# A change to a kernel

A Trainium2 kernel in raw Bass. Each change is traced through the code before it is run; then its result is given, and at the end why.

## The inputs

From the reference program:

~~~python
kernel_name = 'mk_adaln_ffn_d1_seqx_r4_7d5846'
~~~

The reference program's inputs, by name, type and shape:

~~~text
x: float32 [64, 64, 1024]
cond_128: float32 [64, 128]
L0_cond_W0: float32 [128, 128]
L0_cond_b0: float32 [128]
L0_cond_W1: float32 [128, 128]
L0_cond_b1: float32 [128]
L0_cond_W2: float32 [128, 8]
L0_cond_b2: float32 [8]
L0_cond_weight: float32 [8, 64, 64, 1]
L0_cond_bias_k: float32 [8, 64]
L0_ffn_weight: float32 [1024, 1024]
L0_ffn_bias: float32 [1024]
L0_ffn_lora_A: float32 [3, 16, 1024]
L0_ffn_lora_B: float32 [3, 1024, 16]
L0_ffn_lora_start_indices: int32 [4]
~~~

## The kernel

This version passes the check below. Parts that the changes do not touch are left out, as marked.

~~~python
from contextlib import ExitStack
import concourse.bass as bass
from concourse import mybir
BATCH = 64
CHAN = 64
HID = 1024
EMB = 128
NMIX = 8
NLORA = 3
RANK = 16
P = 128
SLOTS = P // CHAN
TILES = BATCH // SLOTS
PAIRS = TILES // 2
KC = HID // P
LR = NLORA * RANK
COLS = HID + LR
HK = KC // 2
HC = COLS // 2
PART = HC // 2
NPART = 2
XC = HK * P
A_AT = HC - LR
B11, B21, T2, T3, T1, B22, T4 = range(7)
NOPS = 7
# ... lines 26 to 28 left out
PLACE = {"A11": 0, "S1": 0, "A12": 1, "S4": 1, "S2": 2, "S3": 3, "A22": 4}
# ... lines 30 to 32 left out
FIRST_X = ((0, 0), (1, 0), (0, 1), (1, 1))
FIRST_PLACE = {(0, 0): 0, (0, 1): 1, (1, 1): 2, (1, 0): 3}
PLAIN = [(i, j, n) for n in range(2) for j in range(2) for i in range(2)]
B_BLOCKS = [(0, 0), (1, 0), (0, 1), (1, 1)]
PIECE_KC = 2
PIECES = [(b, c) for b in B_BLOCKS for c in range(0, HK, PIECE_KC)]
QUADS = ("11", "21", "12", "22")
HALF = 512
NH = HID // HALF
HALVES = [slice(h * HALF, (h + 1) * HALF) for h in range(NH)]
WARM = (20, 5, 5, 15)
SR = SLOTS * RANK
GROUPS = 3
LOW_T = SR
NCASE = NLORA + 1
MISC = GROUPS * SR
SUM_ROWS = GROUPS
BIAS = MISC + SLOTS * SUM_ROWS
UP_ROWS = BIAS + 2
TM_ROWS = BIAS - MISC
UP_DMAS = SLOTS * (GROUPS + 1) + 1
UP_W = LR * HID // P
BIAS_W = HID // P
FILL_W = RANK * HID // P
CONST_PARTS = {"batch_of_row": TILES, "slots": GROUPS * SLOTS, "parity": SLOTS, "batches": BATCH}
REP = P // NMIX
OSET = REP // SLOTS
OG = CHAN // OSET
COND_PARTS = {"cond": BATCH, "w0": P, "w1": P, "w2": NMIX, "b0": 1, "b1": 1}
WN = HID // P
WN_PLACES = 4
def adaln_ffn(nc, x, x_t, cond_pack, b2, mixw, bias_k, wa, up_b, b_rows, w_rows, a_rows, starts, consts, out):
# ... lines 65 to 70 left out
    up_dram = nc.dram_tensor("up_scratch", [GROUPS, NCASE * RANK, HID], F32, kind="Internal").ap()
    ws_dram = nc.dram_tensor("ws_scratch", [SUM_ROWS, NCASE, HID], F32, kind="Internal").ap()
    tm_dram = nc.dram_tensor("tm_scratch", [TM_ROWS, BATCH, CHAN], F32, kind="Internal").ap()
    bias_dram = nc.dram_tensor("bias_scratch", [2, HID], F32, kind="Internal").ap()
    ctx = ExitStack()
    with ctx:
        def sb(name, shape, dt=F32):
            return ctx.enter_context(nc.sbuf_tensor(name, shape, dt))
        def slab(name, size):
            sb(name, [P, size // 4])
            return nc.sbuf_base - size
        def at(name, shape, place, dt=F32):
            return nc.alloc_sbuf_tensor_at(name, shape, dt, offset=place)
        def ps(name, shape):
            return ctx.enter_context(nc.psum_tensor(name, shape, F32))
        def sem(name):
            return ctx.enter_context(nc.semaphore(name))
        wa_hi = sb("wa_hi", [P, NOPS, HK, HC], F32R)
        w_place = slab("w_slab", NOPS * HK * HC * 4)
        wa_lo = at("wa_lo", [P, NOPS, HK, HC], w_place, F32R)
# ... lines 91 to 101 stand in the diff
        cond_part, pos = {}, 0
        for name, width in COND_PARTS.items():
            cond_part[name] = cond_all[:, pos:pos + width]
            pos += width
        h1 = at("h1", [P, BATCH], u_place + 1344)
        h2 = at("h2", [P, BATCH], u_place + 1600)
        tm_sb = at("tm_sb", [BATCH, TM_ROWS, CHAN], u_place)
        att_rep = at("att_rep", [BATCH, REP, NMIX], u_place + 2048)
        att_diag = at("att_diag", [P, OSET, TILES], u_place + 2560)
        att_t = at("att_t", [NMIX, BATCH], u_place + 3584)
        bias_k_sb = at("bias_k_sb", [NMIX, CHAN], u_place + 3840)
        agg_b_hi = at("agg_b_hi", [BATCH, CHAN], u_place + 4096, F32R)
        agg_b_lo = at("agg_b_lo", [BATCH, CHAN], u_place + 4352)
# ... lines 115 to 131 stand in the diff
        p_sum = sb("p_sum", [P, RANK])
        b_cols = sb("b_cols", [P, WN, LR])
        b_red = sb("b_red", [P, WN, NLORA])
        ws_col = sb("ws_col", [P, NCASE, WN])
        ws_hi = sb("ws_hi", [NCASE * WN, P], F32R)
        ws_lo = sb("ws_lo", [NCASE * WN, P], F32R)
        a_sum = sb("a_sum", [LR, 1])
        a_rep = sb("a_rep", [LR, P])
# ... lines 140 to 162 left out
        case_i = sb("case_i", [P, BATCH], I32)
        group_a = ps("group_a", [P, NPART, HALF])
# ... lines 165 to 168 left out
        acc_a, acc_x = group_a[:, :, 0:PART], group_x[:, :, 0:PART]
        cond_ps = t_ps
        mix_ps = [spare_ps, *out_ps, spare_ps]
        abc_ps = out_ps[0][:, 0:LR]
        ws_ps = out_ps[1][0:NCASE * WN, 0:P]
# ... lines 174 to 179 stand in the diff
        cond_in = sem("cond_in")
        b2_in = sem("b2_in")
# ... lines 182 to 185 left out
        up_raw_in = sem("up_raw_in")
        b_cols_in = sem("b_cols_in")
        up_out = sem("up_out")
        ws_out = sem("ws_out")
        tm_out = sem("tm_out")
# ... lines 191 to 193 left out
        up_in = [sem(f"up_in{i}") for i in range(2)]
# ... lines 195 to 202 left out
        blk_cleared = sem("blk_cleared")
# ... lines 204 to 221 left out
        bounds_ready = sem("bounds_ready")
        masks_ready = sem("masks_ready")
# ... lines 224 to 230 stand in the diff
        abc_summed = sem("abc_summed")
        b_scaled = sem("b_scaled")
# ... lines 233 to 238 left out
        up_lo_ready = sem("up_lo_ready")
        x0_hi = sem("x0_hi")
        x0_lo = sem("x0_lo")
        w_hi_ready = sem("w_hi_ready")
        w_lo_ready = sem("w_lo_ready")
        w_sum_ready = sem("w_sum_ready")
        t_op_hi = [sem(f"t_op_hi{k}") for k in range(NOPS)]
        t_op_lo = [sem(f"t_op_lo{k}") for k in range(NOPS)]
        plain_done = sem("plain_done")
        xs_hi_ready = {name: sem(f"xs_hi_{name}") for name in PLACE}
        xs_lo_ready = {name: sem(f"xs_lo_{name}") for name in PLACE}
# ... lines 250 to 257 left out
        c21_made = sem("c21_made")
# ... lines 259 to 269 left out
        half_done = sem("half_done")
# ... lines 271 to 273 left out
        LAST = PAIRS - 1
        def is_pair(q, n):
            return isinstance(q, int) and q == n
# ... lines 277 to 281 left out
        def prod_by(q, name, part=NPART - 1):
# ... lines 283 to 289 left out
        def half_by(q, i, h):
            return q * 4 + (2 * i + h + 1)
# ... lines 292 to 295 left out
        def x_half(i, j):
            return raw[:, i, j * XC:(j + 1) * XC]
# ... lines 298 to 301 left out
        def _(sp):
# ... lines 303 to 305 left out
            def load_w(n):
                (j, half), c = PIECES[n]
                sp.dma_start(w_raw[:, RAW[j, half], c:c + PIECE_KC, :], wa[B_BLOCKS.index((j, half))][:, c:c + PIECE_KC, :]).then_inc(w_in[n], 16)
            def load_wn(n):
                place = n % WN_PLACES
                if n >= WN_PLACES:
                    sp.wait_ge(wn_summed, n - WN_PLACES + 1)
                if n == 0:
                    sp.dma_start(wn_sb[0:LR, 0, :], a_rows).then_inc(wn_in[0], 16)
                else:
                    sp.dma_start(wn_sb[:, place, :], w_rows[n - 1]).then_inc(wn_in[place], 16)
            def load_blk(j, i):
# ... lines 318 to 323 stand in the diff
                    for g in range(GROUPS):
                        lo = g * SR + slot * RANK
                        sp.dma_start(b_sel[lo:lo + RANK, i, :].bitcast(F32),
                                     up_dram[g, bass.ds(case * RANK, RANK), :]).then_inc(up_in[i], 16)
                    lo = MISC + slot * SUM_ROWS
                    sp.dma_start(b_sel[lo:lo + SUM_ROWS, i, :].bitcast(F32),
                                 ws_dram[:, bass.ds(case, 1), :].rearrange("g c o -> (g c) o")).then_inc(up_in[i], 16)
                sp.dma_start(t_parts[MISC:BIAS, i, :].bitcast(F32),
# ... lines 332 to 337 stand in the diff
            load_w(1)
            load_first(1)
            sp.dma_start(b2_sb[:], b2.to_broadcast([BATCH, NMIX])).then_inc(b2_in, 16)
            load_first(2)
            load_first(3)
            load_w(2)
            load_w(3)
# ... lines 345 to 362 stand in the diff
                rows = up_dram[g, :, :].rearrange("c o -> (c o)")
                sp.dma_start(rows[RANK * HID:].rearrange("(p f) -> p f", p=P), part[:, 0:UP_W].bitcast(F32)).then_inc(up_out, 16)
# ... lines 365 to 397 stand in the diff
            def reload_blk(q):
                sp.wait_ge(t_mixed, q * 2)
# ... lines 400 to 428 stand in the diff
                    sp.dma_start(out[TILES - 2 + i][:, HALVES[h]], xo[:, i, HALVES[h]]).then_inc(stored[i], 16)
            for i in range(2):
                sp.wait_ge(stored[i], 16 * (LAST + NH))
# ... lines 432 to 448 left out
        def _(act):
            def x_first_high(k):
                i, j = FIRST_X[k]
                act.wait_ge(x_first_in[k], 16)
                act.activation(xs[:, FIRST_PLACE[i, j], 0, :], x_half(i, j), ACT.Copy).then_inc(x0_hi, 1)
            def w_high(n):
                b, c = PIECES[n]
                act.wait_ge(w_in[n], 16)
# ... lines 457 to 468 stand in the diff
            def z_high(name, source):
                act.activation(quad(z_hi, name), source, ACT.Copy).then_inc(z_hi_ready[name], 1)
            def copy_p1(q):
                act.wait_ge(prods, prod_by(q, "P1"))
                if not is_pair(q, 1):
# ... lines 474 to 476 left out
            def z11_high(q):
                act.wait_ge(c11_made, q)
                act.wait_ge(half_done, half_by(q - 1, 0, 1))
                z_high("11", u[:, 1, :, :])
            def z12_high(q):
                act.wait_ge(c12_made, q)
                z_high("12", u[:, 0, :, :])
            def z22_high(q):
                act.wait_ge(c22_made, q)
                act.wait_ge(half_done, half_by(q - 1, 1, 1))
# ... lines 487 to 492 stand in the diff
                    act.wait_ge(half_done, half_by(q - 1, i, 1))
                act.wait_ge(blk_in[i], (q + 1) * 16 * SLOTS)
                act.activation(blk_hi[:, i, :], blk_f[:, i, :], ACT.Copy).then_inc(blk_hi_ready, 1)
            def t_high(q, i):
                act.wait_ge(t_mixed, tile_by(q, i))
                act.activation(t_parts[0:MISC, i, :], tile_ps[i][0:MISC, 0:P], ACT.Copy).then_inc(t_hi_ready, 1)
            def evict_mix(n):
# ... lines 500 to 506 stand in the diff
                if n == 0:
                    act.activation(wn_sb[0:LR, 0, :], wn_sb[0:LR, 0, :], ACT.Copy, accum_out=a_sum[:, 0:1]).then_inc(wn_summed, 1)
                else:
                    act.activation(wn_sb[:, place, :], wn_sb[:, place, :], ACT.Copy, accum_out=ws_col[:, 0, n - 1:n]).then_inc(wn_summed, 1)
            def tm_rows():
# ... lines 512 to 514 left out
                for n in range(SLOTS):
                    own, pos = const["parity"][0:BATCH, n:n + 1], n * SUM_ROWS
# ... lines 517 to 520 left out
            def plain_high(name, group, done):
                act.wait_ge(plain_done, done)
                z_high(name, group)
# ... lines 524 to 541 left out
            act.activation(att_t[:], cond_ps[0:NMIX, 192:192 + BATCH], ACT.Copy).then_inc(att_t_ready, 1)
            act.wait_ge(up_raw_in, 16)
            act.activation(up_hi[:], up_raw[:], ACT.Copy).then_inc(up_hi_ready, 1)
            w_high(4)
# ... lines 546 to 623 stand in the diff
            dve.memset(warm[:], 0.0).then_inc(warm_ready, 1)
            def x_first_low(k):
                i, j = FIRST_X[k]
                place = FIRST_PLACE[i, j]
                dve.wait_ge(x0_hi, k + 1)
                dve.tensor_tensor(xs[:, place, 1, :], x_half(i, j), xs[:, place, 0, :].bitcast(F32), ALU.subtract).then_inc(x0_lo, 1)
            def w_low(n):
                b, c = PIECES[n]
                part, k = (wa_hi, T3) if b == (0, 1) else (wa_lo, HI[b])
                dve.wait_ge(w_hi_ready, n + 1)
                dve.tensor_tensor(part[:, k, c:c + PIECE_KC, :], w_raw[:, RAW[b], c:c + PIECE_KC, :],
                                  wa_hi[:, HI[b], c:c + PIECE_KC, :].bitcast(F32), ALU.subtract).then_inc(w_lo_ready, 1)
            def w_sum(dst, a, b, before):
                if before:
                    dve.wait_ge(w_sum_ready, before)
# ... lines 639 to 648 stand in the diff
                    dve.tensor_tensor(x_half(1, 0), x_half(0, 0), x_half(1, 0), ALU.subtract).then_inc(s_made, 1)
                elif name == "S2":
                    dve.wait_ge(s_made, sum_by(q, "S3"))
                    dve.wait_ge(xs_lo_ready["A11"], q)
                    dve.tensor_tensor(x_half(0, 0), s1_raw[:], x_half(0, 0), ALU.subtract).then_inc(s_made, 1)
# ... lines 654 to 657 left out
            def left_low(q, name):
                place = PLACE[name]
                dve.wait_ge(xs_hi_ready[name], q)
                dve.tensor_tensor(xs[:, place, 1, :], left_raw(name), xs[:, place, 0, :].bitcast(F32),
                                  ALU.subtract).then_inc(xs_lo_ready[name], 1)
            def make_c11(q):
                dve.wait_ge(prods, prod_by(q, "P2"))
                dve.wait_ge(p1_copied, q)
                if not is_pair(q, 1):
                    dve.wait_ge(z_lo_ready["22"], q)
                dve.tensor_tensor(u[:, 1, :, :], acc_x, u[:, 0, :, :], ALU.add).then_inc(c11_made, 1)
            def make_u2(q):
                dve.wait_ge(prods, prod_by(q, "P6"))
                dve.wait_ge(c11_made, q)
                dve.tensor_tensor(u[:, 0, :, :], acc_a, u[:, 0, :, :], ALU.add).then_inc(u2_made, 1)
            def make_u3(q):
                dve.wait_ge(prods, prod_by(q, "P7"))
                dve.wait_ge(u2_made, q)
# ... lines 676 to 685 stand in the diff
                dve.wait_ge(prods, prod_by(q, "P3"))
                dve.wait_ge(u4_made, q)
                dve.tensor_tensor(u[:, 0, :, :], acc_x, u[:, 0, :, :], ALU.add).then_inc(c12_made, 1)
            def make_c21(q, part):
                dve.wait_ge(prods, prod_by(q, "P4", part))
                dve.tensor_tensor(u[:, 2, part, :], acc_a[:, part, :], u[:, 2, part, :], ALU.add).then_inc(c21_made, 1)
            def z_low(q, name, source):
                dve.wait_ge(z_hi_ready[name], q + 1)
                dve.tensor_tensor(quad(z_lo, name), source, quad(z_hi, name).bitcast(F32), ALU.subtract).then_inc(z_lo_ready[name], 1)
            def p_chain(q, i, order, source):
# ... lines 696 to 705 left out
            def blk_low(q, i):
                dve.wait_ge(blk_hi_ready, blk_by(q, i))
                dve.tensor_tensor(blk_lo[:, i, :], blk_f[:, i, :], blk_hi[:, i, :].bitcast(F32), ALU.subtract).then_inc(blk_lo_ready, 1)
            def t_low(q, i):
                dve.wait_ge(t_hi_ready, tile_by(q, i))
                low = slice(LOW_T, LOW_T + SR)
                dve.tensor_tensor(t_parts[low, i, :], tile_ps[i][low, 0:P], t_parts[low, i, :].bitcast(F32),
                                  ALU.subtract).then_inc(t_lo_ready, 1)
            def add_x(q, i, h):
# ... lines 715 to 725 stand in the diff
                dve.tensor_copy(starts_f[:], starts_i[:]).then_inc(starts_ready, 1)
                dve.wait_ge(starts_ready, 1)
# ... lines 728 to 734 left out
            def number_cases():
                batch = const["batches"]
                dve.tensor_scalar(case_f[:], batch, starts_f[:, 1:2], None, ALU.is_ge).then_inc(case_summed, 1)
                for n in range(2, NCASE):
                    dve.wait_ge(case_summed, n - 1)
                    dve.scalar_tensor_tensor(out=case_f[:], in0=batch, scalar=starts_f[:, n:n + 1], in1=case_f[:],
                                             op0=ALU.is_ge, op1=ALU.add).then_inc(case_summed, 1)
                dve.wait_ge(case_summed, NLORA)
                dve.tensor_copy(case_i[:], case_f[:]).then_inc(case_ready, 1)
# ... lines 744 to 775 left out
            for b in range(SLOTS):
                rows, groups = slice(b * CHAN, (b + 1) * CHAN), slice(b * OSET, (b + 1) * OSET)
                own = cond_ps[rows, 192:192 + BATCH].rearrange("p (t b) -> p b t", b=SLOTS)[:, b, :]
# ... lines 779 to 786 left out
            w_sum(T1, T3, T1, 0)
            dve.wait_ge(agg_b_hi_ready, 1)
# ... lines 789 to 823 stand in the diff
            def p_22(q):
                dve.wait_ge(c22_made, q)
                p_chain(q, 1, 0, u[:, 1, 1, PART - LR:PART])
# ... lines 827 to 904 stand in the diff
                for _ in range(n):
                    pe.matmul(spare_ps[:, 0:P], idle[:], idle[:], start=True, stop=True)
# ... lines 907 to 917 left out
            def plain(n):
                i, j, half = PLAIN[n]
                group = (group_a, group_x)[i]
                place = FIRST_PLACE[i, j]
# ... lines 922 to 926 left out
                lo = wa_hi[:, T3, :, :] if block_of == (0, 1) else wa_lo[:, HI[block_of], :, :]
                for c in range(HK):
                    if i == 0 and c % PIECE_KC == 0:
                        pe.wait_ge(w_lo_ready, PIECES.index((block_of, c)) + 1)
                    own = slice(c * P, (c + 1) * P)
                    for part in range(NPART):
                        cols = slice(part * PART, (part + 1) * PART)
                        for k, (x_part, w_part) in enumerate(((0, hi), (0, lo), (1, hi))):
                            mm = pe.matmul(group[:, part, 0:PART], xs[:, place, x_part, own], w_part[:, c, cols],
                                           start=(j == 0 and c == 0 and k == 0), stop=(j == 1 and c == HK - 1 and k == 2))
                mm.then_inc(plain_done, 1)
            def product(q, name, part):
                group = group_x if name in ("P2", "P7", "P3") else group_a
                left, op = LEFT[name], RIGHT[name]
                place = PLACE[left]
# ... lines 942 to 951 left out
                elif name == "P1":
                    pe.wait_ge(c21_made, q * NPART + (part + 1 - 2 * NPART) if part < NPART - 1 else (q - 1) * NPART)
                elif part == 0:
                    before = {"P2": (c12_made, q - 1), "P6": (p1_copied, q), "P7": (c11_made, q), "P5": (u2_made, q),
                              "P3": (u3_made, q), "P4": (c22_made, q)}[name]
                    pe.wait_ge(*before)
# ... lines 958 to 965 stand in the diff
                for name in names:
                    for part in range(NPART):
                        product(q, name, part)
            def mix_p(q, i):
                pe.wait_ge(p_ready[i], q + 1)
# ... lines 971 to 977 stand in the diff
            def mix_z(q, i, h):
# ... lines 979 to 1000 left out
            def mixing(n):
                if n == 0:
# ... lines 1003 to 1009 stand in the diff
                                   att_diag[:].rearrange("p o t -> p (o t)"), start=True, stop=True)
                mm.then_inc(mix_summed, 1)
# ... lines 1012 to 1022 left out
            plain(3)
            mixing(3)
# ... lines 1025 to 1063 stand in the diff
    from concourse.bass_utils import run_bass_kernel_spmd
    def layout(a, shape, axes):
# ... lines 1066 to 1102 left out
~~~

## The check

Each version is built for the chip and then run in the instruction-level simulator with its race detector on. The run must end, and the outputs must be finite and agree with the reference within bounds. A version can fail by a data race, a semaphore race, a deadlock, NaN or inf, wrong values, a read of memory that it has not written, or a refusal by the build. The simulator fills memory that was never written with NaN and refuses most reads of bytes that still belong to an earlier tile.

## Change 1, to the kernel above

~~~diff
--- before.py
+++ after.py
@@ -91,11 +91,17 @@
         w_raw = at("w_raw", [P, NOPS, HK, HC], w_place)
         RAW = {(0, 0): T1, (1, 0): T4, (0, 1): T3, (1, 1): T2}
         HI = {(0, 0): B11, (1, 0): B21, (0, 1): T4, (1, 1): B22}
+        def op_hi(k):
+            return wa_lo[:, T2, :, :] if k == T4 else wa_hi[:, k, :, :]
+        def op_lo(k):
+            return wa_hi[:, T4, :, :] if k == T2 else wa_lo[:, k, :, :]
         x_place = slab("x_slab", NPLACE * 2 * XC * 4)
         xs = at("xs", [P, NPLACE, 2, XC], x_place, F32R)
         mixw_sb = at("mixw_sb", [P, OG, SLOTS, CHAN], x_place + 4 * 2 * XC * 4)
         raw = sb("raw", [P, 2, HID])
-        s1_raw = sb("s1_raw", [P, XC])
+        s1_place = slab("s1_slab", XC * 4)
+        s1_raw = at("s1_raw", [P, XC], s1_place)
+        up_raw = at("up_raw", [P, UP_W + BIAS_W], s1_place)
         u_place = slab("u_slab", 3 * HC * 4)
         u = at("u", [P, 3, NPART, PART], u_place)
         cond_all = at("cond_all", [P, sum(COND_PARTS.values())], u_place)
@@ -115,17 +121,17 @@
         z_place = slab("z_slab", 2 * 2 * COLS * 4)
         z_hi = at("z_hi", [P, 2, COLS], z_place, F32R)
         z_lo = at("z_lo", [P, 2, COLS], z_place + 2 * COLS * 4, F32R)
-        up_raw = at("up_raw", [P, UP_W + BIAS_W], z_place)
-        up_hi = at("up_hi", [P, UP_W + BIAS_W], z_place + 1568, F32R)
-        up_lo = at("up_lo", [P, UP_W + BIAS_W], z_place + 3136, F32R)
         io_place = slab("io_slab", 2 * 2 * HID * 4)
         xo = at("xo", [P, 2, HID], io_place)
         b_sel = at("b_sel", [P, 2, HID], io_place + 2 * HID * 4, F32R)
         wn_sb = at("wn_sb", [P, WN_PLACES, HID], io_place)
         mix = sb("mix", [P, TILES, CHAN])
         blk_f = sb("blk_f", [P, 2, P])
-        blk_hi = sb("blk_hi", [P, 2, P], F32R)
-        blk_lo = sb("blk_lo", [P, 2, P], F32R)
+        blk_place = slab("blk_slab", 2 * 2 * P * 4)
+        blk_hi = at("blk_hi", [P, 2, P], blk_place, F32R)
+        blk_lo = at("blk_lo", [P, 2, P], blk_place + 2 * P * 4, F32R)
+        up_hi = at("up_hi", [P, UP_W + BIAS_W], blk_place, F32R)
+        up_lo = sb("up_lo", [P, UP_W + BIAS_W], F32R)
         t_parts = sb("t_parts", [P, 2, P], F32R)
         p_sel = sb("p_sel", [P, 2, MISC])
         p_own = sb("p_own", [P, NLORA, RANK])
@@ -174,6 +180,7 @@
         tile_ps = [t_ps, spare_ps]
         x_first_in = [sem(f"x_first_in{k}") for k in range(4)]
         raw_in = sem("raw_in")
+        raw12_in = sem("raw12_in")
         x_in = [sem(f"x_in{i}") for i in range(2)]
         w_in = [sem(f"w_in{n}") for n in range(len(PIECES))]
         wn_in = [sem(f"wn_in{n}") for n in range(WN_PLACES)]
@@ -224,7 +231,7 @@
         case_summed = sem("case_summed")
         case_ready = sem("case_ready")
         mix_summed = sem("mix_summed")
-        mix_ready = [sem(f"mix_ready{n}") for n in range(2)]
+        mix_ready = sem("mix_ready")
         wn_summed = sem("wn_summed")
         a_summed = sem("a_summed")
         a_rep_ready = sem("a_rep_ready")
@@ -318,6 +325,21 @@
                 for b in range(SLOTS):
                     own = slice(b * CHAN, (b + 1) * CHAN)
                     sp.dma_start(blk_f[own, i, own], mix[own, j, :]).then_inc(blk_in[i], 16)
+            def fill_b(j, i):
+                for slot in range(SLOTS):
+                    case = sp.value_load(case_i[0:1, bass.ds(j * SLOTS + slot, 1)], min_val=0, max_val=NCASE - 1)
+                    for g in range(GROUPS):
+                        lo = g * SR + slot * RANK
+                        sp.dma_start(b_sel[lo:lo + RANK, i, :].bitcast(F32),
+                                     up_dram[g, bass.ds(case * RANK, RANK), :]).then_inc(up_in[i], 16)
+                sp.dma_start(t_parts[MISC:BIAS, i, :].bitcast(F32),
+                             tm_dram.rearrange("n b c -> n (b c)")[:, bass.ts(j, P)]).then_inc(up_in[i], 16)
+            def fill_ws(j, i):
+                for slot in range(SLOTS):
+                    case = sp.value_load(case_i[0:1, bass.ds(j * SLOTS + slot, 1)], min_val=0, max_val=NCASE - 1)
+                    lo = MISC + slot * SUM_ROWS
+                    sp.dma_start(b_sel[lo:lo + SUM_ROWS, i, :].bitcast(F32),
+                                 ws_dram[:, bass.ds(case, 1), :].rearrange("g c o -> (g c) o")).then_inc(up_in[i], 16)
             def fill_up(j, i):
                 for slot in range(SLOTS):
                     case = sp.value_load(case_i[0:1, bass.ds(j * SLOTS + slot, 1)], min_val=0, max_val=NCASE - 1)
@@ -332,6 +354,11 @@
                              tm_dram.rearrange("n b c -> n (b c)")[:, bass.ts(j, P)]).then_inc(up_in[i], 16)
             def load_x(j, i):
                 sp.dma_start(xo[:, i, :], x[j]).then_inc(x_in[i], 16)
+            def load_raw(q):
+                sp.dma_start(x_half(0, 0), x_t[q][:, 0, 0:XC]).then_inc(raw_in, 16)
+                sp.dma_start(raw[:, 1, :], x_t[q][:, 1, :]).then_inc(raw_in, 16)
+            def load_raw12(q):
+                sp.dma_start(x_half(0, 1), x_t[q][:, 0, XC:]).then_inc(raw12_in, 16)
             sp.dma_start(cond_all[:], cond_pack).then_inc(cond_in, 16)
             load_first(0)
             load_w(0)
@@ -345,18 +372,21 @@
             sp.dma_start(bias_k_sb[:], bias_k).then_inc(bias_k_in, 16)
             sp.dma_start(const_all[:], consts).then_inc(const_in, 16)
             sp.dma_start(starts_i[:], starts.to_broadcast([P, NLORA + 1])).then_inc(starts_in, 16)
+            sp.dma_start(up_raw[:], up_b).then_inc(up_raw_in, 16)
+            load_w(4)
+            load_w(5)
             sp.wait_ge(mixw_cleared, 1)
             for b in range(SLOTS):
                 sp.dma_start(mixw_sb[b * CHAN:(b + 1) * CHAN, :, b, :], mixw).then_inc(mixw_in, 16)
-            sp.dma_start(up_raw[:], up_b).then_inc(up_raw_in, 16)
-            for n in range(4, len(PIECES)):
-                load_w(n)
+            load_w(6)
+            load_w(7)
             load_wn(0)
+            load_wn(1)
+            sp.wait_ge(x0_lo, len(FIRST_X))
+            load_raw(1)
+            load_raw12(1)
+            load_wn(2)
             sp.dma_start(b_cols[:], b_rows).then_inc(b_cols_in, 16)
-            sp.wait_ge(x0_lo, len(FIRST_X))
-            sp.dma_start(raw[:], x_t[1]).then_inc(raw_in, 16)
-            for n in range(1, WN_PLACES):
-                load_wn(n)
             sp.wait_ge(up_hi_ready, 1)
             sp.wait_ge(up_lo_ready, 1)
             for g, part in enumerate((up_hi, up_hi, up_lo)):
@@ -365,33 +395,35 @@
                 sp.dma_start(rows[0:RANK * HID].rearrange("(p f) -> p f", p=P), part[:, 0:FILL_W].bitcast(F32)).then_inc(up_out, 16)
             for n, part in enumerate((up_hi, up_lo)):
                 sp.dma_start(bias_dram[n, :].rearrange("(p f) -> p f", p=P), part[:, UP_W:].bitcast(F32)).then_inc(up_out, 16)
-            for n in range(WN_PLACES, WN + 1):
-                load_wn(n)
+            load_wn(3)
             sp.wait_ge(ones_made, 1)
             for i in range(2):
                 sp.dma_start(t_parts[BIAS:UP_ROWS, i, :].bitcast(F32), ones[:, i * P:(i + 1) * P]).then_inc(ones_in, 16)
+            sp.wait_ge(blk_cleared, 1)
+            sp.wait_ge(mix_ready, OG // 2)
+            for i in range(2):
+                load_blk(i, i)
             sp.wait_ge(tm_ready, 2 * SLOTS)
             sp.dma_start(tm_dram.rearrange("n b c -> b n c"), tm_sb[:]).then_inc(tm_out, 16)
-            sp.wait_ge(blk_cleared, 1)
-            for n in range(2):
-                sp.wait_ge(mix_ready[n], 2)
-            for i in range(2):
-                load_blk(i, i)
-            sp.wait_ge(wn_summed, WN + 1)
-            for i in range(2):
-                load_x(i, i)
+            for n in range(WN_PLACES, WN + 1):
+                load_wn(n)
+            sp.wait_ge(wn_summed, WN)
             sp.wait_ge(up_out, 16 * (2 * GROUPS + 2))
+            sp.wait_ge(tm_out, 16)
+            sp.wait_ge(case_ready, 1)
             for i in range(2):
                 sp.dma_start(b_sel[BIAS:UP_ROWS, i, :].bitcast(F32), bias_dram).then_inc(bias_in, 16)
+                fill_b(i, i)
             sp.wait_ge(ws_hi_ready, 1)
             sp.wait_ge(ws_lo_ready, 1)
             for g, part in enumerate((ws_hi, ws_hi, ws_lo)):
                 sp.dma_start(ws_dram[g, :, :].rearrange("c (b o) -> (c b) o", o=P), part[:].bitcast(F32)).then_inc(ws_out, 16)
-            sp.wait_ge(case_ready, 1)
-            sp.wait_ge(tm_out, 16)
+            sp.wait_ge(wn_summed, WN + 1)
+            for i in range(2):
+                load_x(i, i)
             sp.wait_ge(ws_out, 16 * SUM_ROWS)
             for i in range(2):
-                fill_up(i, i)
+                fill_ws(i, i)
             def store(q, i):
                 sp.wait_ge(half_added, half_by(q, i, 1))
                 sp.dma_start(out[q * 2 + i], xo[:, i, :]).then_inc(stored[i], 16)
@@ -400,29 +432,33 @@
                 sp.wait_ge(blk_lo_ready, q * 2)
                 for i in range(2):
                     load_blk(q * 2 + i, i)
-            def load_raw(q):
-                sp.wait_ge(xs_lo_ready["S4"], q - 1)
-                sp.wait_ge(xs_lo_ready["A22"], q - 1)
-                sp.dma_start(raw[:], x_t[q]).then_inc(raw_in, 16)
             def refill(q, i):
                 sp.wait_ge(half_done, half_by(q - 1, i, 1))
                 fill_up(q * 2 + i, i)
             def reload_x(q, i):
                 sp.wait_ge(stored[i], q * 16)
                 load_x(q * 2 + i, i)
+            def second_tile(q):
+                reload_x(q, 1)
+                refill(q, 1)
             def body(q):
+                if not is_pair(q, 1):
+                    store(q - 2, 1)
+                if not is_pair(q, LAST):
+                    sp.wait_ge(xs_lo_ready["A22"], q)
+                    load_raw(q + 1)
+                if not is_pair(q, 1):
+                    second_tile(q - 1)
+                if not is_pair(q, LAST):
+                    sp.wait_ge(xs_lo_ready["S4"], q)
+                    load_raw12(q + 1)
                 reload_blk(q)
-                if is_pair(q, 1):
-                    load_raw(q + 1)
                 refill(q, 0)
                 store(q - 1, 0)
-                if not is_pair(q, 1) and not is_pair(q, LAST):
-                    load_raw(q + 1)
                 reload_x(q, 0)
-                refill(q, 1)
-                store(q - 1, 1)
-                reload_x(q, 1)
             all_pairs(sp, body)
+            store(LAST - 1, 1)
+            second_tile(LAST)
             for i in range(2):
                 for h in range(NH):
                     sp.wait_ge(half_added, half_by(LAST, i, h))
@@ -457,12 +493,14 @@
                 act.activation(wa_hi[:, HI[b], c:c + PIECE_KC, :], w_raw[:, RAW[b], c:c + PIECE_KC, :], ACT.Copy).then_inc(w_hi_ready, 1)
             def t_op_high(k, made):
                 act.wait_ge(w_sum_ready, made)
-                act.activation(wa_hi[:, k, :, :], w_raw[:, k, :, :], ACT.Copy).then_inc(t_op_hi[k], 1)
+                act.activation(op_hi(k), w_raw[:, k, :, :], ACT.Copy).then_inc(t_op_hi[k], 1)
             def left_high(q, name, free):
                 if name in SUMS:
                     act.wait_ge(s_made, sum_by(q, name))
+                elif name == "A12":
+                    act.wait_ge(raw12_in, q * 16)
                 else:
-                    act.wait_ge(raw_in, q * 16)
+                    act.wait_ge(raw_in, q * 32)
                 if free is not None:
                     act.wait_ge(prods, prod_by(*free))
                 act.activation(xs[:, PLACE[name], 0, :], left_raw(name), ACT.Copy).then_inc(xs_hi_ready[name], 1)
@@ -487,6 +525,7 @@
                 z_high("22", u[:, 1, :, :])
             def z21_high(q):
                 act.wait_ge(c21_made, q * NPART)
+                act.wait_ge(half_done, half_by(q - 1, 1, 1))
                 z_high("21", u[:, 2, :, :])
             def blk_high(q, i):
                 if not is_pair(q, 0):
@@ -500,7 +539,7 @@
                 act.wait_ge(mix_summed, n + 1)
                 lo = n * 2 * OSET
                 act.activation(mix[:, :, lo:lo + 2 * OSET].rearrange("p t o -> p o t"),
-                               mix_ps[n][:].rearrange("p (o t) -> p o t", t=TILES), ACT.Copy).then_inc(mix_ready[0], 1)
+                               mix_ps[n][:].rearrange("p (o t) -> p o t", t=TILES), ACT.Copy).then_inc(mix_ready, 1)
             def sum_wn(n):
                 place = n % WN_PLACES
                 act.wait_ge(wn_in[place], 16 * (n // WN_PLACES + 1))
@@ -546,78 +585,73 @@
             w_high(5)
             act.wait_ge(agg_b_summed, 1)
             act.activation(agg_b_hi[:], cond_ps[0:BATCH, 0:CHAN], ACT.Copy).then_inc(agg_b_hi_ready, 1)
-            act.wait_ge(up_out, 16 * (2 * GROUPS + 2))
             plain_high("11", acc_a, 3)
-            evict_mix(0)
-            plain_high("21", acc_x, 4)
+            for n in range(3):
+                evict_mix(n)
             w_high(6)
             w_high(7)
-            evict_mix(2)
+            plain_high("21", acc_x, 4)
+            evict_mix(3)
             tm_rows()
             sum_wn(0)
-            t_op_high(T1, 1)
+            sum_wn(1)
+            sum_wn(2)
             act.wait_ge(plain_done, 5)
             left_high(1, "A11", None)
-            sum_wn(1)
+            act.wait_ge(plain_done, 6)
             t_op_high(T2, 3)
-            act.wait_ge(plain_done, 6)
-            t_op_high(T3, 2)
-            sum_wn(2)
             plain_high("12", acc_a, 7)
             left_high(1, "A12", None)
             sum_wn(3)
             plain_high("22", acc_x, 8)
             left_high(1, "S2", None)
+            t_op_high(T3, 2)
             left_high(1, "S3", None)
-            sum_wn(4)
+            act.wait_ge(up_out, 16 * (2 * GROUPS + 2))
             for i in range(2):
                 blk_high(0, i)
-            t_op_high(T4, 4)
-            for n in range(5, WN + 1):
-                sum_wn(n)
             def body(q):
                 more = not is_pair(q, LAST)
                 if is_pair(q, 1):
                     act.wait_ge(tm_out, 16)
                     copy_p1(q)
+                    for i in (1, 0):
+                        t_high(0, i)
+                    t_op_high(T1, 1)
                     left_high(q, "S1", (q, "P1"))
-                    t_high(0, 1)
+                    sum_wn(4)
                     left_high(q, "S4", (q, "P2"))
-                    t_high(0, 0)
+                    for n in range(5, WN + 1):
+                        sum_wn(n)
+                    t_op_high(T4, 4)
                     left_high(q, "A22", None)
                     act.wait_ge(ws_turned, 1)
                     act.activation(ws_hi[:], ws_ps, ACT.Copy).then_inc(ws_hi_ready, 1)
-                    z11_high(q)
-                    blk_high(q, 0)
                 else:
+                    z21_high(q - 1)
                     left_high(q, "A22", (q - 1, "P4"))
-                    z21_high(q - 1)
+                    z22_high(q - 1)
+                    blk_high(q - 1, 1)
                     copy_p1(q)
+                    for i in (1, 0):
+                        t_high(q - 1, i)
                     left_high(q, "S1", (q, "P1"))
-                    blk_high(q, 0)
                     left_high(q, "S4", (q, "P2"))
-                    z11_high(q)
-                    blk_high(q, 1)
+                z11_high(q)
+                blk_high(q, 0)
                 if more:
                     left_high(q + 1, "S3", (q, "P7"))
                     left_high(q + 1, "A11", (q, "P5"))
-                if is_pair(q, 1):
-                    z22_high(q)
-                    if more:
-                        left_high(q + 1, "A12", (q, "P3"))
-                    blk_high(q, 1)
-                    t_high(q, 1)
-                else:
-                    z22_high(q)
-                    if more:
-                        left_high(q + 1, "A12", (q, "P3"))
-                    t_high(q, 1)
+                    left_high(q + 1, "A12", (q, "P3"))
                 z12_high(q)
-                t_high(q, 0)
                 if more:
                     left_high(q + 1, "S2", (q, "P6"))
             all_pairs(act, body)
             z21_high(LAST)
+            z22_high(LAST)
+            blk_high(LAST, 1)
+            for i in (1, 0):
+                t_high(LAST, i)
         @block.vector
         def _(dve):
             dve.memset(idle[:], 0.0).then_inc(idle_ready, 1)
@@ -639,10 +673,12 @@
                 dve.tensor_tensor(w_raw[:, dst, :, :], w_raw[:, a, :, :], w_raw[:, b, :, :], ALU.subtract).then_inc(w_sum_ready, 1)
             def t_op_low(k):
                 dve.wait_ge(t_op_hi[k], 1)
-                dve.tensor_tensor(wa_lo[:, k, :, :], w_raw[:, k, :, :], wa_hi[:, k, :, :].bitcast(F32), ALU.subtract).then_inc(t_op_lo[k], 1)
+                dve.tensor_tensor(op_lo(k), w_raw[:, k, :, :], op_hi(k).bitcast(F32), ALU.subtract).then_inc(t_op_lo[k], 1)
             def left_sum(q, name):
                 if name == "S1":
-                    dve.wait_ge(raw_in, q * 16)
+                    dve.wait_ge(raw_in, q * 32)
+                    if not is_pair(q, 1):
+                        dve.wait_ge(xs_lo_ready["S1"], q - 1)
                     dve.tensor_tensor(s1_raw[:], x_half(1, 0), x_half(1, 1), ALU.add).then_inc(s_made, 1)
                 elif name == "S3":
                     dve.wait_ge(s_made, sum_by(q, "S1"))
@@ -676,10 +712,11 @@
                 if not is_pair(q, 1):
                     dve.wait_ge(z_lo_ready["21"], q)
                 dve.tensor_tensor(u[:, 2, :, :], acc_x, u[:, 0, :, :], ALU.add).then_inc(u3_made, 1)
-            def make_u4_c22(q):
+            def make_u4(q):
                 dve.wait_ge(prods, prod_by(q, "P5"))
                 dve.wait_ge(u3_made, q)
                 dve.tensor_tensor(u[:, 0, :, :], acc_a, u[:, 0, :, :], ALU.add).then_inc(u4_made, 1)
+            def make_c22(q):
                 dve.wait_ge(z_lo_ready["11"], q + 1)
                 dve.tensor_tensor(u[:, 1, :, :], acc_a, u[:, 2, :, :], ALU.add).then_inc(c22_made, 1)
             def make_c12(q):
@@ -715,11 +752,6 @@
                 dve.wait_ge(x_in[i], (q + 1) * 16)
                 dve.wait_ge(half_done, half_by(q, i, h))
                 dve.tensor_tensor(xo[:, i, HALVES[h]], out_ps[h][:], xo[:, i, HALVES[h]], ALU.add).then_inc(half_added, 1)
-            def evict_mix(n):
-                dve.wait_ge(mix_summed, n + 1)
-                lo = n * 2 * OSET
-                dve.tensor_copy(mix[:, :, lo:lo + 2 * OSET].rearrange("p t o -> p o t"),
-                                mix_ps[n][:].rearrange("p (o t) -> p o t", t=TILES)).then_inc(mix_ready[1], 1)
             def make_masks():
                 dve.wait_ge(starts_in, 16)
                 dve.wait_ge(const_in, 16)
@@ -789,35 +821,31 @@
             dve.tensor_tensor(agg_b_lo[:], cond_ps[0:BATCH, 0:CHAN], agg_b_hi[:].bitcast(F32),
                               ALU.subtract).then_inc(agg_b_lo_ready, 1)
             z_low(0, "11", acc_a)
-            evict_mix(1)
-            z_low(0, "21", acc_x)
-            number_cases()
             w_low(6)
             w_low(7)
+            z_low(0, "21", acc_x)
             w_sum(T3, T2, T3, 1)
             w_sum(T2, T2, T1, 2)
-            evict_mix(3)
+            number_cases()
+            dve.wait_ge(wn_summed, 1)
+            dve.tensor_copy(a_rep[:], a_sum[:, 0:1].to_broadcast([LR, P])).then_inc(a_rep_ready, 1)
             left_low(1, "A11")
+            z_low(0, "12", acc_a)
+            dve.wait_ge(masks_ready, NLORA)
+            p_chain(0, 0, 0, group_a[:, 1, PART - LR:PART])
+            dve.wait_ge(up_lo_ready, 1)
             left_sum(1, "S1")
             left_sum(1, "S3")
             left_sum(1, "S2")
-            z_low(0, "12", acc_a)
-            dve.wait_ge(masks_ready, NLORA)
-            p_chain(0, 0, 0, group_a[:, 1, PART - LR:PART])
-            w_sum(T4, T4, T2, 3)
-            left_low(1, "A12")
             z_low(0, "22", acc_x)
             p_chain(0, 1, 1, group_x[:, 1, PART - LR:PART])
-            left_sum(1, "S4")
-            dve.wait_ge(w_sum_ready, 4)
+            left_low(1, "A12")
             t_op_low(T2)
             left_low(1, "S2")
+            t_op_low(T3)
+            left_low(1, "S3")
             for i in range(2):
                 blk_low(0, i)
-            left_low(1, "S3")
-            t_op_low(T3)
-            dve.wait_ge(wn_summed, 1)
-            dve.tensor_copy(a_rep[:], a_sum[:, 0:1].to_broadcast([LR, P])).then_inc(a_rep_ready, 1)
             def p_12(q):
                 dve.wait_ge(c12_made, q)
                 p_chain(q, 0, 1, u[:, 0, 1, PART - LR:PART])
@@ -827,78 +855,91 @@
             def body(q):
                 more = not is_pair(q, LAST)
                 if is_pair(q, 1):
+                    for i in (1, 0):
+                        t_low(0, i)
                     t_op_low(T1)
                     left_low(q, "S1")
-                    t_low(0, 1)
                     make_c11(q)
-                    t_low(0, 0)
+                    w_sum(T4, T4, T2, 3)
+                    left_sum(q, "S4")
                     left_low(q, "S4")
+                    make_u2(q)
                     sum_cases()
-                    make_u2(q)
+                    make_u3(q)
+                    make_u4(q)
+                    t_op_low(T4)
                     left_low(q, "A22")
-                    t_op_low(T4)
-                    make_u3(q)
                     dve.wait_ge(ws_hi_ready, 1)
                     dve.tensor_tensor(ws_lo[:], ws_ps, ws_hi[:].bitcast(F32), ALU.subtract).then_inc(ws_lo_ready, 1)
+                    make_c12(q)
                     left_sum(q + 1, "S1")
                     left_sum(q + 1, "S3")
                     left_low(q + 1, "S3")
-                    add_x(0, 0, 0)
-                    add_x(0, 0, 1)
+                    left_low(q + 1, "A11")
+                    for h in range(NH):
+                        add_x(0, 0, h)
                     z_low(q, "11", u[:, 1, :, :])
+                    make_c22(q)
+                    add_x(0, 1, 0)
+                    p_22(q)
+                    add_x(0, 1, 1)
                     blk_low(q, 0)
-                    make_u4_c22(q)
-                    p_22(q)
+                    p_12(q)
+                    left_sum(q + 1, "S2")
+                    left_low(q + 1, "A12")
+                    make_c21(q, 0)
+                    make_c21(q, 1)
+                    z_low(q, "12", u[:, 0, :, :])
+                    left_low(q + 1, "S2")
+                    left_sum(q + 1, "S4")
+                    return
+                z_low(q - 1, "21", u[:, 2, :, :])
+                left_low(q, "A22")
+                z_low(q - 1, "22", u[:, 1, :, :])
+                blk_low(q - 1, 1)
+                for i in (1, 0):
+                    t_low(q - 1, i)
+                left_low(q, "S1")
+                make_c11(q)
+                left_low(q, "S4")
+                add_x(q - 1, 0, 0)
+                if more:
+                    left_sum(q + 1, "S1")
+                    left_sum(q + 1, "S3")
+                make_u2(q)
+                add_x(q - 1, 0, 1)
+                z_low(q, "11", u[:, 1, :, :])
+                blk_low(q, 0)
+                make_u3(q)
+                if more:
+                    left_low(q + 1, "S3")
+                add_x(q - 1, 1, 0)
+                make_u4(q)
+                make_c22(q)
+                p_22(q)
+                if more:
                     left_low(q + 1, "A11")
                     left_sum(q + 1, "S2")
-                    add_x(0, 1, 0)
-                    make_c12(q)
-                    p_12(q)
-                    add_x(0, 1, 1)
-                    z_low(q, "22", u[:, 1, :, :])
-                    blk_low(q, 1)
-                else:
-                    add_x(q - 1, 0, 0)
-                    z_low(q - 1, "21", u[:, 2, :, :])
-                    left_low(q, "A22")
-                    left_low(q, "S1")
-                    add_x(q - 1, 0, 1)
-                    blk_low(q, 0)
-                    make_c11(q)
-                    left_low(q, "S4")
-                    add_x(q - 1, 1, 0)
-                    z_low(q, "11", u[:, 1, :, :])
-                    make_u2(q)
-                    add_x(q - 1, 1, 1)
-                    blk_low(q, 1)
-                    make_u3(q)
-                    if more:
-                        left_sum(q + 1, "S1")
-                        left_sum(q + 1, "S3")
-                        left_low(q + 1, "S3")
-                    make_u4_c22(q)
-                    p_22(q)
-                    if more:
-                        left_low(q + 1, "A11")
-                        left_sum(q + 1, "S2")
-                    make_c12(q)
-                    p_12(q)
-                    z_low(q, "22", u[:, 1, :, :])
-                t_low(q, 1)
-                t_low(q, 0)
+                make_c12(q)
+                p_12(q)
                 make_c21(q, 0)
+                if more:
+                    left_low(q + 1, "A12")
                 make_c21(q, 1)
                 z_low(q, "12", u[:, 0, :, :])
                 if more:
-                    left_low(q + 1, "A12")
                     left_low(q + 1, "S2")
                     left_sum(q + 1, "S4")
+                add_x(q - 1, 1, 1)
             all_pairs(dve, body)
-            add_x(LAST, 0, 0)
             z_low(LAST, "21", u[:, 2, :, :])
-            add_x(LAST, 0, 1)
-            for h in range(NH):
-                add_x(LAST, 1, h)
+            z_low(LAST, "22", u[:, 1, :, :])
+            blk_low(LAST, 1)
+            for i in (1, 0):
+                t_low(LAST, i)
+            for i in range(2):
+                for h in range(NH):
+                    add_x(LAST, i, h)
         @block.tensor
         def _(pe):
             def keep_warm(n):
@@ -958,8 +999,8 @@
                 cols = slice(part * PART, (part + 1) * PART)
                 for c in range(HK):
                     own = slice(c * P, (c + 1) * P)
-                    for k, (x_part, w_part) in enumerate(((0, wa_hi), (0, wa_lo), (1, wa_hi))):
-                        mm = pe.matmul(group[:, part, 0:PART], xs[:, place, x_part, own], w_part[:, op, c, cols],
+                    for k, (x_part, w_part) in enumerate(((0, op_hi(op)), (0, op_lo(op)), (1, op_hi(op)))):
+                        mm = pe.matmul(group[:, part, 0:PART], xs[:, place, x_part, own], w_part[:, c, cols],
                                        start=(c == 0 and k == 0), stop=(c == HK - 1 and k == 2))
                 mm.then_inc(prods, 1)
             def products(q, *names):
@@ -971,7 +1012,7 @@
                 pe.wait_ge(blk_in[i], (q + 1) * 16 * SLOTS)
                 if is_pair(q, 0):
                     pe.wait_ge(agg_b_lo_ready, 1)
-                    pe.wait_ge(mix_ready[1], 2)
+                    pe.wait_ge(mix_ready, OG // 2)
                 else:
                     pe.wait_ge(t_lo_ready, tile_by(q - 1, i))
                 pe.matmul(tile_ps[i][0:MISC, 0:P], p_sel[:, i, :], blk_f[:, i, :], start=True, stop=True).then_inc(t_mixed, 1)
@@ -1003,7 +1044,7 @@
                     pe.wait_ge(mixw_in, 16 * SLOTS)
                     pe.wait_ge(diag_ready, SLOTS)
                 if n == 3:
-                    pe.wait_ge(mix_ready[0], 1)
+                    pe.wait_ge(mix_ready, 1)
                 for k in range(2):
                     cols = slice(k * OSET * TILES, (k + 1) * OSET * TILES)
                     mm = pe.matmul(mix_ps[n][:, cols], mixw_sb[:, 2 * n + k, :, :].rearrange("p b i -> p (b i)"),
@@ -1025,39 +1066,35 @@
             for n in range(4, len(PLAIN)):
                 plain(n)
             def body(q):
+                products(q, "P1")
+                for i in (1, 0):
+                    mix_p(q - 1, i)
+                products(q, "P2")
                 if is_pair(q, 1):
-                    products(q, "P1")
-                    mix_p(0, 1)
-                    products(q, "P2")
-                    mix_p(0, 0)
                     pe.wait_ge(a_rep_ready, 1)
                     pe.matmul(abc_ps, a_rep[:], ident[0:LR, 0:LR], start=True, stop=True).then_inc(abc_summed, 1)
-                    products(q, "P6", "P7")
+                    products(q, "P6", "P7", "P5")
                     pe.wait_ge(ws_col_ready, 1)
                     pe.matmul(ws_ps, ws_col[:].rearrange("p c n -> p (c n)"), ident[:], start=True, stop=True).then_inc(ws_turned, 1)
-                    mix_z(0, 0, 0)
-                    mix_z(0, 0, 1)
-                    products(q, "P5")
-                    mix_z(0, 1, 0)
                     products(q, "P3")
-                    mix_z(0, 1, 1)
-                else:
-                    products(q, "P1")
-                    mix_z(q - 1, 0, 1)
-                    products(q, "P2")
-                    mix_z(q - 1, 1, 0)
-                    products(q, "P6")
-                    mix_z(q - 1, 1, 1)
-                    products(q, "P7", "P5", "P3")
-                mix_p(q, 1)
-                product(q, "P4", 0)
-                mix_p(q, 0)
-                product(q, "P4", 1)
-                mix_z(q, 0, 0)
+                    for i in range(2):
+                        for h in range(NH):
+                            mix_z(0, i, h)
+                    products(q, "P4")
+                    return
+                mix_z(q - 1, 0, 0)
+                products(q, "P6")
+                mix_z(q - 1, 0, 1)
+                products(q, "P7")
+                mix_z(q - 1, 1, 0)
+                products(q, "P5", "P3", "P4")
+                mix_z(q - 1, 1, 1)
             all_pairs(pe, body)
-            mix_z(LAST, 0, 1)
-            for h in range(NH):
-                mix_z(LAST, 1, h)
+            for i in (1, 0):
+                mix_p(LAST, i)
+            for i in range(2):
+                for h in range(NH):
+                    mix_z(LAST, i, h)
 def kernel(**inputs):
     import numpy as np
     import concourse.bacc as bacc
~~~

### Trace

1. The diff in order.
- Aliases: `op_hi(T4)` is `wa_lo[T2]` and `op_lo(T2)` is `wa_hi[T4]`. `up_raw` moves onto `s1_raw`, `up_hi` onto `blk_hi/blk_lo`, and `up_lo` gets its own space.
- Semaphores: `raw12_in` is new and `mix_ready` becomes one counter.
- SP: `fill_b`/`fill_ws`, `load_raw` in two DMAs plus `load_raw12`, a new prologue order, a new `body`, and a tail.
- ACT: all four `evict_mix`, half_done wait in `z21_high`, a new order.
- DVE: a wait in S1, `make_u4`/`make_c22` split, `w_sum(T4)` moved into the first body.
- PE: `mix_p(q-1)` after P1(q), `mix_z(q-1)` spread through pair q.

2. Sizes. `up_raw` is 392 words, 1568 B, in a 2048 B slab. `up_hi` is 1568 B in the 2048 B blk slab, so it covers `blk_hi` and part of `blk_lo`. SBUF grows by 1568 B. NPLACE and several buffers are left out, so no total can be formed.

3. Is `up_raw` dead when `s1_raw` is first written? DVE runs `dve.wait_ge(up_lo_ready, 1)` and then `left_sum(1, "S1")`. The line making `up_lo` is left out, but it is the last use of `up_raw`, after the ACT copy to `up_hi`. Closed on that name. For `up_hi`, ACT waits `up_out >= 128`. The DMAs number 3*2+2=8, giving 128, and they read `up_hi` and `up_lo`. `blk_high(0, i)` follows the wait, and `blk_low` waits for `blk_hi_ready`.

4. Weight slots. `w_raw` and `wa_lo` share bytes. Until the plain products end with block (0,1), `wa_hi[T4]` is its high part and `wa_hi[T3]` its low part. PLAIN entries 4 and 5 use that block, so it is free at `plain_done` 6. ACT waits 6 before `t_op_high(T2, 3)`, and DVE's `t_op_low(T2)` waits `t_op_hi[T2]` before writing `wa_hi[T4]`. `w_raw[T2]` survives, because the low part no longer overwrites it. `w_sum(T4, T4, T2, 3)` then reads it and raises the count to 4. `t_op_high(T4, 4)` overwrites `wa_lo[T2]` only after that. `t_op_low(T2)`, the other DVE reader, stands earlier in the DVE's strict FIFO, with further instructions between. `t_op_low(T4)` takes `w_raw[T4]` minus `wa_lo[T2]` in place. The product uses the same two functions. Values agree.

5. Could `load_raw(q+1)` land under a reader? It overwrites (0,0), (1,0) and (1,1), guarded by `xs_lo_ready["A22"] >= q`. For q=1, DVE does S2 low and S3 low in the prologue, then the S4 sum, S4 low and A22 low in the body. For q=2, the S2 low and S4 sum close body(1), and A22 low is in body(2). Each low waits for its ACT copy. All readers precede. `load_raw12(q+1)` waits for S4 low, the last user of (0,1). Counts: two DMAs give 32 per pair, matching `q * 32`; one gives 16, matching `q * 16`. The S1 wait for `xs_lo_ready["S1"]` q-1 protects `s1_raw`.

6. Prologue memory. `wn_sb` places 0 and 1 are `xo`; 2 and 3 are `b_sel`. `wn_summed >= 8` covers sums 0..7, so places 2 and 3 are finished before the bias and `fill_b` DMAs. Load 8 is in place 0, and `load_x` waits for 9. `up_in`: `fill_b` has 2*3+1=7 DMAs and `fill_ws` has 2, together UP_DMAS=9. The tm read waits `tm_out`, and the up read waits 128.

7. The blk loads now precede the `tm_ready` wait. Does `mix_p(0, 0)` overwrite `t_ps` while `tm_rows` could be reading `cond_ps`? The source lines are left out. PE issues `mix_p` after P1, whose left operand A11 is made by ACT after `tm_rows`. The operand wait of `product` is among left-out lines, but its place is unchanged. This closes whichever source `tm_rows` has. `mix_ready >= 4` covers every eviction; `mixing(3)` needs only the first, and the ACT order makes count 1 mean n=0.

8. First-pair progress. PE: P1, `mix_p(0,1)`, `mix_p(0,0)`, P2, abc. `a_rep` needs sum 0, done in ACT's prologue. ACT copies P1 and makes the t highs, T1 and S1. Sum 4 needs load 4, which needs only one sum. S4 needs DVE's `make_c11` and S4 sum, which need P2. Sums 5..8 follow, so SP passes 8 and DVE's `sum_cases` can finish. P6, P7, P5, ws transpose and P3 follow. Then `mix_z(0, 0, *)` uses both `out_ps` without an add, and half_done reaches 2.

9. Does ACT's `z11_high(1)` (half_done 2) block DVE before its adds? DVE's `left_low(2, "S3")` waits on ACT past `z11_high` and `blk_high(1, 0)`. Those need half_done 2 and `blk_in` 64. SP reaches `reload_blk(1)` after A22 and S4 low, both already done. So A11 low runs, then the adds, then PE's `mix_z(0, 1, *)`, then P4 after `make_c22`. No cycle.

10. Trip q=2. ACT `z21_high(1)` needs c21 2 and half_done 4, both met. P1(2) precedes `mix_p(1,1)` and `mix_p(1,0)`. `t_high(1, i)` overwrites `t_parts` rows that `mix_z(0)` read, and ACT has passed half_done 4 in `blk_high(1, 1)`. `z11_high(2)` needs 6, reached by `mix_z(1, 0, 1)` after P6. DVE's `add_x(1, 0, 0)` needs 5, available after P2. SP: `store(0,1)` needs 4; `load_raw(3)` needs A22 2; `second_tile(1)`; `load_raw12(3)` needs S4 2; `reload_blk(2)` needs 4 and 4. `make_c11(2)` waits `z_lo_ready["22"]` 2, raised just before.

11. Can P4 destroy P5 between `make_u4` and the later `make_c22`? P4 waits `c22_made` q, and P3 uses `group_x`. In the first pair `make_c12` precedes `make_c22`, with separate sources. The `u[2]` read is ordered, since `make_u4` waited `u3_made`. `ws_ps` shares `out_ps[1]` with `mix_z`; `up_in` full implies `ws_out` was issued after `ws_lo_ready`.

12. Last pair: SP skips the raw loads, stores (LAST-1,1) and runs `second_tile(LAST)`. PE, ACT and DVE finish mix, t and the four halves. Stores per tile slot number LAST plus 2, matching `16 * (LAST + NH)`.

13. No fault is found. The riskiest access is `op_hi(T4)` written over `w_raw[T2]`, closed by `w_sum_ready` 4. What remains uncertain is the space, which the printed lines cannot settle, and left-out waits in `product` and `mix_z`. The version is expected to pass.

Verdict before the run: it passes the check (chance of passing: 80 in 100).

### Result

The version passed the check. It also gave the right result on a Trainium2 chip.

## Why change 1 passed

A near version failed with a data race:

~~~text
RaceCondition: Single-core race (core 0)
WRITE(z_hi_66) without proper synchronization with prior op READ(z_hi_66) which is PE instruction #623, but this WRITE is only synchronized with PE instructions through #620.
Prior Instruction I-2431 :  PE Matmult out=[dt.float32@out_ps1_set:[[512, 128], [1, 512]]] in=[dt.float32r@z_hi_66_set+1584:[[2144, 128], [1, 512]], dt.float32r@blk_lo_72_set+128:[[256, 128], [1, 128]]] start_tensor_calc=False stop_tensor_calc=False tile_size=(128, 128) tile_position=(0, 0) 
[cut]
~~~

From that version to this one:

~~~diff
--- before.py
+++ after.py
@@ -522,9 +522,9 @@
             def z22_high(q):
                 act.wait_ge(c22_made, q)
-                if not is_pair(q, 0):
-                    act.wait_ge(half_done, half_by(q - 1, 1, 1))
+                act.wait_ge(half_done, half_by(q - 1, 1, 1))
                 z_high("22", u[:, 1, :, :])
             def z21_high(q):
                 act.wait_ge(c21_made, q * NPART)
+                act.wait_ge(half_done, half_by(q - 1, 1, 1))
                 z_high("21", u[:, 2, :, :])
             def blk_high(q, i):
~~~

The tight place is `z_hi` of tile 1, rewritten by `z21_high`. In the new PE body `mix_z(q - 1, 1, 1)` stands after `products(q, "P5", "P3", "P4")`. `c21_made` at `q * NPART` therefore proves P4(q) is complete but says nothing of that later `mix_z`. The added `act.wait_ge(half_done, half_by(q - 1, 1, 1))` does: for q=2 it asks for 8, the count that `mix_z(1, 1, 1)` brings.

The near version lacks that line. Its message names a read of `z_hi_66` at +1584 with 512 columns. A row is 2144 = 2*1072, so this is tile 1, columns 512 to 1023. `blk_lo_72` at +128 is tile 1 as well. The reader is a half-1 `mix_z` of tile 1. The write is likely `z21_high`: if its quadrant is tile 1, columns 0 to 535 (the definition of `quad` is left out), it overlaps columns 512 to 535. Synchronisation reached only #620, while the read is #623.

In the old order `mix_z(q-1, 1, 1)` preceded P4(q), so `c21_made` covered it. For q=1 that still holds. The other edit, dropping `is_pair(q, 0)`, looks inert, since every printed call has q of at least 1. The rule, a write ordered after every earlier read, comes from the message.

The trace in hindsight. The forecast was right, but the deciding access was only grazed. Step 10 tested `z21_high(1)` with "c21 2 and half_done 4, both met", as a question of progress. It did not ask what the wait protects, nor try q=2, the first pair whose previous `mix_z(1, 1, 1)` follows P4. Step 13 named `op_hi(T4)` as the riskiest access instead. Step 7 leaned on left-out lines of `tm_rows` and `product`; step 3 on the left-out line making `up_lo`. The pass settles the space doubt of step 2 and, for the simulator, the unseen waits named in step 13; the correct chip run agrees.

To carry over. When consumer matmuls are moved behind a later product on the PE queue, recheck each overwrite of their operands on a middle pair: a wait on that product's result no longer covers them, so the overwrite needs one that does, such as a wait on the consumers' own count or on a later matmul's.
